# A change to a kernel

A Trainium2 kernel in Tile. Each change is traced through the code before it is run; then its result is given, and at the end why.

## The inputs

From the reference program:

~~~python
kernel_name = 'mk_macaron_d1_jaxref_r4_e3b5d6'
~~~

The reference program's inputs, by name, type and shape:

~~~text
L0_attn_x: float32 [2, 1024, 512]
L0_attn_Wq: float32 [512, 512]
L0_attn_Wk: float32 [512, 512]
L0_attn_Wv: float32 [512, 256]
L0_attn_Wgk1: float32 [512, 16]
L0_attn_Wgk2: float32 [16, 512]
L0_attn_bgk2: float32 [512]
L0_attn_Wg: float32 [512, 256]
L0_attn_Wnorm: float32 [64]
L0_attn_Wo: float32 [256, 512]
L0_ffn_gate_w: float32 [64, 512]
L0_ffn_mask_up_w: float32 [8, 512, 8]
L0_ffn_gate_proj_w: float32 [8, 352, 512]
L0_ffn_up_proj_w: float32 [8, 352, 512]
L0_ffn_down_proj_w: float32 [8, 512, 352]
L0_ffn_inv_map: int32 [8, 8]
~~~

## The kernel

This version passes the check below. Parts that the changes do not touch are left out, as marked.

~~~python
from contextlib import ExitStack, nullcontext
from itertools import chain, islice, repeat
import concourse.bass as bass
import concourse.tile as tile
from concourse import mybir
from concourse._compat import with_exitstack
from concourse.masks import make_identity
F32 = mybir.dt.float32
F32R = mybir.dt.float32r
I32 = mybir.dt.int32
U32 = mybir.dt.uint32
AF = mybir.ActivationFunctionType
ALU = mybir.AluOpType
AX = mybir.AxisListType
PSUM = bass.MemoryType.PSUM
DRAM = bass.MemoryType.DRAM
P = 128
B, L, D = 2, 1024, 512
NT = B * L
NJ = NT // P
KD = D // P
EPS = 1e-5
H, DK, DV, LOW = 4, 128, 64, 16
CH = 64
TA = 256
NBLK = TA // P
NTA = L // TA
GATE_NORM = 16.0
NE, NG, GS, DI = 64, 8, 8, 352
GC = (DI + P - 1) // P
NC = NG * GC
TF = 512
NTT = TF // P
ENDS = (0, NG - 1)
CAP = 1472
TILES = [min(TF, CAP - i) for i in range(0, CAP, TF)]
NYD = len(TILES) * TF
LROW = 32
RING = 5
UNITS = 3
ITEM = UNITS * D
NSTG = 3
NAT = 14
NEG = -3.0e38
TINY = 2.0 ** -126
ORDER = [0, 2, 1, 3]
@with_exitstack
def macaron_kernel(
    ctx: ExitStack,
    tc: tile.TileContext,
    x: bass.AP,
    w_ffn: bass.AP,
    w_att: bass.AP,
    wgk1: bass.AP,
    wgk2: bass.AP,
    bgk2: bass.AP,
    wnorm: bass.AP,
    gate_wT: bass.AP,
    mask_upT: bass.AP,
    mask_up4: bass.AP,
    inv_map: bass.AP,
    out: bass.AP,
):
    nc = tc.nc
    glob = ctx.enter_context(tc.tile_pool(name="glob", bufs=1))
    ring = ctx.enter_context(tc.tile_pool(name="ring", bufs=RING))
    stgp = ctx.enter_context(tc.tile_pool(name="stg", bufs=NSTG))
    xnp = ctx.enter_context(tc.tile_pool(name="xnp", bufs=4))
    sml = ctx.enter_context(tc.tile_pool(name="sml", bufs=2))
    dram = ctx.enter_context(tc.tile_pool(name="dram", bufs=1, space=DRAM))
    psm = ctx.enter_context(tc.tile_pool(name="psm", bufs=3, space=PSUM))
    psp = ctx.enter_context(tc.tile_pool(name="psp", bufs=1, space=PSUM))
    def ctile(shape, name, dtype=F32):
        return glob.tile(shape, dtype, tag=name, name=name)
    def dtile(shape, name):
        return dram.tile(shape, F32, tag=name, name=name)
    def pm():
        return psm.tile([P, D], F32, tag="m", name="pm")
    def pp():
        return psp.tile([P, D], F32, tag="p", name="pp")
    def py(i, shape, name):
        return psp.tile(shape, F32, tag=f"y{i}", name=name)
    xr = x.rearrange("b (n p) d -> (b n) p d", p=P)
    outr = out.rearrange("b (n p) d -> (b n) p d", p=P)
    X = [ctile([P, D], f"X{j}") for j in range(NJ)]
    for j in range(NTT):
        (nc.scalar if j % 2 else nc.sync).dma_start(X[j], xr[j])
    nc.scalar.preload_act_table_set("exp_and_others")
    xn_d = [dtile([P, 2, KD, TF], f"xn_d{t}") for t in range(NT // TF)]
    sm_d = [[dtile([P, TF], f"sm_d{h}_{t}") for t in range(NT // TF)] for h in range(2)]
    lrow_d = [dtile([TF, NG, LROW], f"lrow_d{t}") for t in range(NT // TF)]
    xnr_d = dtile([NT, D], "xnr_d")
    list_d = [
        {g: dtile([NT, LROW], f"list_d{n}_{g}") for g in range(NG) if g not in ENDS}
        for n in range(2)
    ]
    listed_by = {g: [] for g in range(NG)}
    SYNC = mybir.DependencyInfo(mybir.DependencyClass.Sync, mybir.DependencyReason.DATA)
    y_d = [dtile([NYD, D], f"y_d{i}") for i in range(2)]
    mt_d = {c: dtile([P, 2 * P], f"mt_d{c}") for c in range(NC) if c // GC in ENDS}
    ident = ctile([P, P], "ident")
    make_identity(nc, ident)
# ... lines 103 to 107 left out
    before = ctile([P, P], "before")
# ... lines 109 to 116 left out
    most = ctile([1, 1], "most", I32)
    lrow = ctile([P, NTT, NG, LROW], "lrow", F32R)
    mgw = [ctile([P, D], f"mgw{h}", F32R) for h in range(2)]
    mhalf = ctile([P, NBLK * H], "mhalf")
    nc.gpsimd.memset(mhalf, -0.5)
    class Feeder:
        def __init__(self):
# ... lines 124 to 132 left out
            for u, (kind, n, c, _) in enumerate(self.units):
                key = (kind, n, c)
                if key not in self.first:
                    self.first[key] = u
                    self.order.append(key)
                self.last[key] = u
            self.slots = {}
# ... lines 140 to 143 left out
        def load(self):
            u = self.loaded
            if u >= len(self.units) or u - self.split >= NSTG:
                return
            kind, n, c, i = self.units[u]
            src = w_ffn if kind == "f" else w_att
            t = stgp.tile([P, D], F32, tag="stg", name="stg")
            nc.sync.dma_start(t, src[c][:, i * D : (i + 1) * D])
            self.stg[u] = t
            self.loaded += 1
        def step(self):
            u = self.split
            if u >= len(self.units):
                return False
            kind, n, c, i = self.units[u]
            key = (kind, n, c)
            if self.order.index(key) >= self.retired + RING:
                return False
            while self.loaded <= u:
                self.load()
            if u == self.first[key]:
                self.slots[key] = ring.tile([P, 2 * ITEM], F32R, tag="w", name="w")
# ... lines 166 to 169 left out
            hi = t[:, i * D : (i + 1) * D]
            nc.scalar.copy(hi, s)
            sub = nc.gpsimd if u < UNITS or (u < 15 and i == 2) else nc.vector
            queue = pow_first if sub is nc.gpsimd else norm_first
            with tc.issue_after(queue[0].ins) if u < 15 else nullcontext():
                sub.tensor_tensor(t[:, ITEM + i * D : ITEM + (i + 1) * D], s, hi, ALU.subtract)
            self.split += 1
            return True
        def tick(self, n):
            for _ in range(n):
                if not self.step():
                    break
            for _ in range(NSTG):
                self.load()
        def get(self, kind, n, c):
            key = (kind, n, c)
            while self.split <= self.last[key]:
                assert self.step(), key
            return self.slots[key]
        def retire(self):
            self.retired += 1
# ... lines 191 to 201 left out
    ORDER_ONLY = mybir.DependencyInfo(mybir.DependencyClass.NoSync, mybir.DependencyReason.DATA)
    def in_order(i):
        if tables["last"] is not None:
            tc.add_manual_dep(i.ins, tables["last"].ins.name, ORDER_ONLY, reason="table order")
        tables["last"] = i
    def act(out, in_, func, **kw):
        if tables["on"]:
            need = "sigmoid_and_others" if func == AF.Sigmoid else "natural_log_exp_and_others"
            if tables["set"] != need:
                in_order(nc.scalar.preload_act_table_set(need))
                tables["set"] = need
        i = nc.scalar.activation(out, in_, func, **kw)
        if tables["on"]:
            in_order(i)
        else:
            tables["last"] = i
    def attention_setup():
        for half in range(2):
            nc.gpsimd.dma_start(wn[half * 64 : half * 64 + 64], wnorm.unsqueeze(1))
        gk1 = stgp.tile([P, D], F32, tag="stg", name="gk1")[:, 0 : KD * LOW]
        gk1 = gk1.rearrange("p (k n) -> p k n", n=LOW)
        nc.gpsimd.dma_start(gk1, wgk1.rearrange("(k p) n -> p k n", p=P))
        nc.gpsimd.memset(gk1s.bitcast(F32), 0.0)
        for q in range(3):
            nc.gpsimd.tensor_copy(gk1s[:, :, q * 32 : q * 32 + LOW], gk1)
        nc.gpsimd.tensor_tensor(gk1s[:, :, 96 : 96 + LOW], gk1, gk1s[:, :, 0:LOW], ALU.subtract)
        gk2 = stgp.tile([P, D], F32, tag="stg", name="gk2")
        nc.gpsimd.memset(gk2, 0.0)
        for q in range(4):
            nc.gpsimd.dma_start(gk2[q * 32 : q * 32 + LOW], wgk2)
        for q in (0, 2):
            nc.gpsimd.dma_start(gk2[q * 32 + LOW : q * 32 + LOW + 1], bgk2.unsqueeze(0))
        nc.gpsimd.tensor_copy(gk2s, gk2)
        nc.gpsimd.tensor_tensor(gk2s[64:96], gk2[64:96], gk2s[64:96], ALU.subtract)
    def mm3(dst, lh, ll, rh, rl, start, stop):
        nc.tensor.matmul(dst, lh, rh, start=start, stop=False)
        nc.tensor.matmul(dst, lh, rl, start=False, stop=False)
        nc.tensor.matmul(dst, ll, rh, start=False, stop=stop)
    def layernorm_stats(js, after=None):
        n = len(js)
        st = sml.tile([P, n, 6], F32, tag="ln_st", name="ln_st")
        mv = sml.tile([P, n, 2], F32, tag="ln_mv", name="ln_mv")
        for i, j in enumerate(js):
            st_i = nc.vector.bn_stats(st[:, i], X[j])
            if after is not None:
                tc.add_manual_dep(st_i.ins, after.ins.name, ORDER_ONLY, reason="norm order")
            nc.vector.bn_aggr(mv[:, i], st[:, i])
        ve = sml.tile([P, n], F32, tag="ln_ve", name="ln_ve")
        nc.vector.tensor_scalar(ve, mv[:, :, 1], EPS, None, ALU.add)
        rstd = sml.tile([P, n], F32, tag="ln_rstd", name="ln_rstd")
        pow_end[0] = nc.gpsimd.tensor_tensor(rstd, ve, mhalf[:, :n], ALU.pow)
        return mv, rstd
    def normed_T(j, i, mv, rstd, xh, xl, ps, r, keep=False):
        xn = rt.tile([P, D], F32, tag="b2", name="xn", bufs=2)
# ... lines 256 to 261 left out
        for k in range(KD):
            nc.tensor.transpose(pt[:, k], xn[:, k * P : (k + 1) * P], ident)
        s = slice(i * P, (i + 1) * P)
        nc.scalar.copy(xh[:, :, s], pt)
        nc.vector.tensor_tensor(xl[:, :, s], pt, xh[:, :, s], ALU.subtract)
    rt = ctx.enter_context(tc.tile_pool(name="rt", bufs=1))
    def router_setup(setup, gw, idx_i):
        def stile(shape, name, dtype=F32):
            return setup.tile(shape, dtype, tag=name, name=name)
# ... lines 271 to 289 left out
        nc.vector.tensor_scalar(rmask[:, 9:10], q[:, 0:1], 2.0, None, ALU.is_equal)
        for g in (0, 3):
            for a in range(2):
                nc.vector.tensor_scalar(
                    rmask[:, a * 4 + g : a * 4 + g + 1], q[:, 1:2], float(g), rmask[:, 8 + a : 9 + a],
                    ALU.is_equal, ALU.mult,
                )
        nc.vector.tensor_tensor(fold, ident[:, 0:NE], ident[:, NE : 2 * NE], ALU.add)
        idx = stile([NE, NE], "idx")
        nc.vector.tensor_copy(idx, idx_i)
        neg = stile([NE, NE], "neg")
        nc.vector.tensor_scalar(neg, idx, 0.0, float(NE), ALU.is_lt, ALU.mult)
        nc.vector.tensor_tensor(idx, idx, neg, ALU.add)
        nc.vector.tensor_scalar(idx, idx, 0.0, float(NE - 1), ALU.max, ALU.min)
        nc.vector.tensor_scalar(perm, idx, row[0:NE], None, ALU.is_equal)
    def list_setup():
        nc.gpsimd.memset(before, 1.0)
        nc.gpsimd.affine_select(
            out=before, in_=before, compare_op=ALU.is_ge, fill=0.0, base=-1,
            pattern=[[1, P]], channel_multiplier=-1,
        )
        nc.gpsimd.memset(allones, 1.0)
        nc.gpsimd.memset(count, 0.0)
        nc.gpsimd.memset(lrow.bitcast(F32), 0.0)
        ti = rt.tile([P, 2, NJ], I32, tag="ti", name="ti")
        nc.gpsimd.iota(ti[:, 0], pattern=[[P, NJ]], base=0, channel_multiplier=1)
        nc.gpsimd.iota(ti[:, 1], pattern=[[-P, NJ]], base=NT - 1, channel_multiplier=-1)
        nc.gpsimd.tensor_copy(token, ti[:, 0])
        nc.gpsimd.tensor_copy(from_end, ti[:, 1])
    def rows_setup():
        for h in range(2):
            raw = stgp.tile([P, D], F32, tag="stg", name="raw")
            nc.gpsimd.dma_start(raw, mask_up4[h])
            nc.gpsimd.tensor_copy(mgw[h], raw)
            nc.gpsimd.tensor_tensor(raw, raw, mgw[h], ALU.subtract)
            nc.gpsimd.tensor_scalar(raw, raw, rmask[:, 9:10], None, ALU.mult)
            nc.gpsimd.tensor_scalar(mgw[h], mgw[h], rmask[:, 8:9], None, ALU.mult)
            nc.gpsimd.tensor_tensor(mgw[h], mgw[h], raw, ALU.add)
        zero = stgp.tile([P, D], F32, tag="stg", name="zero")
        nc.gpsimd.memset(zero, 0.0)
        for y in y_d:
            nc.gpsimd.dma_start(y[CAP:NYD], zero[0 : NYD - CAP])
    prep_end = [None]
    def prep(t, res, alloc, each=False):
        js = range(t * NTT, (t + 1) * NTT)
        xh = xnp.tile([P, KD, TF], F32R, tag="xn", name="xh")
        xl = xnp.tile([P, KD, TF], F32R, tag="xn", name="xl")
        res["xn"] = (xh, xl)
        stats = None if each else layernorm_stats(js, prep_end[0])
        yield
        for i, j in enumerate(js):
            mv, rstd = layernorm_stats([j]) if each else stats
            normed_T(j, i, mv, rstd, xh, xl, pm() if each else alloc(), 0 if each else i, True)
            yield
        nc.sync.dma_start(xn_d[t][:, 0], xh.bitcast(F32))
        nc.sync.dma_start(xn_d[t][:, 1], xl.bitcast(F32))
        pl = alloc()
        for n, xx in enumerate((xh, xl)):
            for k in range(KD):
                nc.tensor.matmul(
                    pl, gws[:, k].rearrange("p a e -> p (a e)"), xx[:, k],
                    start=(n == 0 and k == 0), stop=(n == 1 and k == KD - 1),
                )
        lgT = rt.tile([P, TF], F32, tag="b2", name="lgT", bufs=2)
        nc.scalar.copy(lgT, pl)
        yield
        pl = alloc()[:, 0 : NTT * NE].rearrange("p (i e) -> p i e", e=NE)
        for i in range(NTT):
            nc.tensor.matmul(pl[:, i], lgT[:, i * P : (i + 1) * P], fold, start=True, stop=True)
        lg = rt.tile([P, NTT, NE], F32, tag="lg", name="lg")
        nc.vector.tensor_copy(lg, pl)
        yield
        mx = sml.tile([P, NTT, 8], F32, tag="mx", name="mx")
        rest = rt.tile([P, NTT, NE], F32, tag="rest", name="rest")
        for i in range(NTT):
            nc.vector.max(mx[:, i], lg[:, i])
            nc.vector.match_replace(rest[:, i], mx[:, i], lg[:, i], NEG)
        ex = rt.tile([P, NTT, NE], F32, tag="ex", name="ex")
        nc.vector.tensor_tensor(ex, lg, mx[:, :, 0:1].to_broadcast([P, NTT, NE]), ALU.subtract)
        act(ex, ex, AF.Exp)
        yield
        ssum = sml.tile([P, NTT], F32, tag="ssum", name="ssum")
        nc.vector.tensor_reduce(ssum, ex, AX.X, ALU.add)
        rsum = sml.tile([P, NTT], F32, tag="rsum", name="rsum")
# ... lines 374 to 382 left out
        wT = rt.tile([NE, TF], F32, tag="b2", name="wT", bufs=2)
        nc.scalar.copy(wT, pw)
        yield
        pf = alloc()[:, 0 : NTT * NE].rearrange("p (i e) -> p i e", e=NE)
        for i in range(NTT):
            nc.tensor.matmul(pf[:, i], wT[:, i * P : (i + 1) * P], perm, start=True, stop=True)
        fl = rt.tile([P, NTT * NG, GS], F32, tag="lg", name="fl")
        nc.vector.tensor_copy(fl, pf.rearrange("p i (g s) -> p (i g) s", s=GS))
        es = rt.tile([P, NTT * NG, GS], F32, tag="rest", name="es")
        act(es, fl, AF.Exp)
        sc = sml.tile([P, NTT * NG], F32, tag="sc", name="sc")
# ... lines 394 to 399 left out
        gs = sml.tile([P, NTT * NG], F32, tag="gs", name="gs")
        nc.vector.tensor_reduce(gs, es, AX.X, ALU.add)
        em = sml.tile([P, NTT * NG], F32, tag="em", name="em")
# ... lines 403 to 414 left out
        for h in range(2):
# ... lines 416 to 422 left out
            if h == 0:
                sm = res["sm"] = rt.tile([P, TF], F32R, tag="sm", name="sm", bufs=2)
            else:
                sm = rt.tile([P, TF], F32, tag="b2", name="sm", bufs=2)
            nc.scalar.copy(sm, ph)
            nc.sync.dma_start(sm_d[h][t], sm.bitcast(F32))
            yield
    def place(n, t, alloc):
        o = ORDER.index(t) * NTT
        blk = slice(t * NTT, (t + 1) * NTT)
        sel = sml.tile([P, NTT, NG], F32, tag="sel", name="sel")
        nc.vector.tensor_scalar(sel, sh[:, blk], 0.0, None, ALU.is_gt)
# ... lines 435 to 447 left out
        un = sml.tile([P, NTT, NG], F32, tag="un", name="un")
# ... lines 449 to 454 left out
        nc.vector.tensor_copy(place_i[:, blk], place_f[:, blk])
        nc.vector.tensor_scalar(un, place_f[:, blk], float(CAP), None, ALU.min)
        nc.vector.tensor_copy(yrow_i[:, blk], un)
        if t == ORDER[-1]:
            mf = sml.tile([1, 1], F32, tag="mf", name="mf")
# ... lines 460 to 466 left out
    def indirect(**kw):
        i = nc.gpsimd.indirect_dma_start(**kw)
        if indirects[0] is not None:
            tc.add_manual_dep(i.ins, indirects[0].ins.name, ORDER_ONLY, reason="order")
        indirects[0] = i
        return i
    def to_list(n, g, j, rows):
        i = indirect(
            out=list_d[n][g][:, :],
            out_offset=bass.IndirectOffsetOnAxis(ap=place_i[:, j, g : g + 1], axis=0),
            in_=rows, in_offset=None,
        )
        for o in listed_by[g]:
            tc.declare_no_dep(i.ins, o.ins, reason="other rows of the list")
        listed_by[g].append(i)
    def ffn(n, res0, filler, last):
        first = n == 0
        with ExitStack() as es:
            kr = es.enter_context(tc.tile_pool(name=f"kr{n}", bufs=2, reuse_waits="tile"))
            kf = es.enter_context(tc.tile_pool(name=f"kf{n}", bufs=2, reuse_waits="tile"))
            fill = []
            def slot():
                for it, k in fill:
                    for _ in range(k):
                        next(it, None)
            def drain():
                for it, _ in fill:
                    for _ in it:
                        pass
            pend = []
            steps = [0]
            for g in listed_by:
                listed_by[g] = []
            def chunk(w, nt, xh, xl, mt=None, sm=None):
                wk = w.rearrange("p (h u) -> p h u", h=2)
                si = steps[0]
                steps[0] += 1
                s = slice(0, nt)
                for half in range(2):
                    ps = py(2 * si + half, [P, D], "pgu") if first and si < 2 else pm()
                    ps = ps[:, s]
                    for k in range(KD):
                        o = k * 256 + half * P
                        mm3(
                            ps, wk[:, 0, o : o + P], wk[:, 1, o : o + P], xh[:, k, s], xl[:, k, s],
                            k == 0, mt is None and k == KD - 1,
                        )
                    if mt is not None:
                        nc.tensor.matmul(
                            ps, mt[:, half * P : half * P + P], sm, start=False, stop=True
                        )
                    if half == 0:
                        a = kf.tile([P, TF], F32, tag="a", name="a")
                        act(a[:, s], ps, AF.Sigmoid)
                        nc.vector.tensor_tensor(a[:, s], a[:, s], ps, ALU.mult)
                    else:
                        nc.vector.tensor_tensor(a[:, s], a[:, s], ps, ALU.mult)
                        ah = kr.tile([P, TF], F32R, tag="ah", name="ah")
                        nc.scalar.copy(ah[:, s], a[:, s])
                        al = kr.tile([P, TF], F32R, tag="al", name="al")
                        nc.vector.tensor_tensor(al[:, s], a[:, s], ah[:, s], ALU.subtract)
                    slot()
                return ah, al
            def down():
                if not pend:
                    return
                c, w, nt, ah, al, d, retire, end = pend.pop()
                i = c % GC
                if i == 0:
                    d["y"] = [py(b, [P, D], "y") for b in range(NTT)]
                for b in range(NTT):
                    s = slice(b * P, min(nt, (b + 1) * P))
                    mm3(
                        d["y"][b][0 : s.stop - s.start], ah[:, s], al[:, s], w[:, 2 * D : 3 * D],
                        w[:, ITEM + 2 * D : ITEM + 3 * D], i == 0, i == GC - 1,
                    )
                if retire:
                    feeder.retire()
                if i == GC - 1:
                    end(d["y"])
            def run(c, nt, d, mt, retire, end):
                w = feeder.get("f", n, c)
                ah, al = chunk(w, nt, d["xn"][0], d["xn"][1], mt, d.get("sm"))
                down()
                pend.append((c, w, nt, ah, al, d, retire, end))
                slot()
                if c % GC == GC - 1:
                    drain()
                feeder.tick(UNITS)
            def load_mu(kd, h):
                t = [
                    kd.tile([P, D], F32, tag="xr", name=f"mu_{a}", bufs=3 if h == 0 else 2).bitcast(F32R)
                    for a in "hl"
                ]
                src = mu[:, :, h * 32 : h * 32 + 32].rearrange("p k (g s) -> p k g s", s=GS)
                hi, lo = (v.rearrange("p (k g q s) -> p k g q s", g=4, q=4, s=GS) for v in t)
                for q in range(4):
                    nc.vector.tensor_copy(hi[:, :, :, q], src)
                    nc.vector.tensor_tensor(lo[:, :, :, q], src, hi[:, :, :, q], ALU.subtract)
                return t
            def make_mt(c, mus, w):
                g = (c // GC) % 4
                pt = (pm() if c < GC else pp())[:, 0 : 2 * P]
                for i, (a, half) in enumerate(((0, 0), (0, 1), (1, 0))):
                    for k in range(KD):
                        nc.tensor.matmul(
                            pt, mus[a][:, k * P : (k + 1) * P],
                            w[:, half * ITEM + k * 256 : half * ITEM + k * 256 + 256],
                            start=(i == 0 and k == 0), stop=(i == 2 and k == KD - 1),
                        )
                mt = kr.tile([P, 2 * P], F32R, tag="mt", name="mt", bufs=GC)
                nc.scalar.copy(mt, pt)
                lo = kf.tile([P, D], F32, tag="row", name="mtl", bufs=4)[:, 0 : 2 * P]
                nc.vector.tensor_tensor(lo, pt, mt, ALU.subtract)
                nc.vector.tensor_scalar(lo, lo, rmask[:, 4 + g : 5 + g], None, ALU.mult)
                nc.vector.scalar_tensor_tensor(mt, mt, rmask[:, g : g + 1], lo, ALU.mult, ALU.add)
                nc.sync.dma_start(mt_d[c], mt.bitcast(F32))
                return mt
            def load_mt(c):
                mt = kr.tile([P, 2 * P], F32R, tag="mt", name="mt", bufs=GC)
                nc.sync.dma_start(mt.bitcast(F32), mt_d[c])
                return mt
            def load_tile(t, h):
                xh = xnp.tile([P, KD, TF], F32R, tag="xn", name="xh")
                xl = xnp.tile([P, KD, TF], F32R, tag="xn", name="xl")
                nc.sync.dma_start(xh.bitcast(F32), xn_d[t][:, 0])
                nc.sync.dma_start(xl.bitcast(F32), xn_d[t][:, 1])
                sm = rt.tile([P, TF], F32R, tag="sm", name="sm", bufs=2)
                nc.sync.dma_start(sm.bitcast(F32), sm_d[h][t])
                return {"xn": (xh, xl), "sm": sm}
            def add_dense(g, t):
                def end(y):
                    for b in range(NTT):
                        j = t * NTT + b
                        nc.vector.scalar_tensor_tensor(
                            X[j], y[b], sh[:, j, g : g + 1], X[j], ALU.mult, ALU.add
                        )
                        if g == ENDS[-1]:
                            last(j)
                return end
            def load_list(g, t):
                d = {}
                for i in range(NTT):
                    j = t * NTT + i
                    if i == 0:
                        lr = kr.tile([P, NTT, LROW], F32, tag="lr", name="lr")
                        nc.sync.dma_start(
                            lr, lrow_d[t].rearrange("(i p) g c -> g p i c", p=P)[g]
                        )
                    to_list(n, g, j, lr[:, i])
                    yield
            def lists(g):
                return chain.from_iterable(load_list(g, t) for t in ORDER)
            def paced(steps, at):
                for i in range(at[-1] + 1):
                    for _ in range(at.count(i)):
                        next(steps, None)
                    yield
            def bring(g, j, d, ks):
                h, q = divmod(g, 4)
                nt = TILES[j]
                lt = ks.tile([P, NTT, LROW], F32R, tag="lt", name="lt")
                ld = nc.sync.dma_start(
                    lt.bitcast(F32),
                    list_d[n][g][j * TF : (j + 1) * TF].rearrange("(b p) c -> p b c", p=P),
                )
                for i in listed_by[g]:
                    tc.add_manual_dep(ld.ins, i.ins.name, SYNC, reason="list")
                ids = sml.tile([P, NTT], I32, tag="ids", name="ids")
                nc.gpsimd.tensor_copy(ids, lt.bitcast(F32)[:, :, 3 * GS])
                part = slice(q * LROW, q * LROW + LROW)
                xr = {}
                def gather(b):
                    xr[b] = ks.tile([P, D], F32, tag="xr", name="xr", bufs=3)
                    indirect(
                        out=xr[b][:, :], out_offset=None, in_=xnr_d[:, :],
                        in_offset=bass.IndirectOffsetOnAxis(ap=ids[:, b : b + 1], axis=0),
                    )
                def masked(b):
                    ps = pm()
                    nc.tensor.matmul(
                        ps, lm[part, b * P : (b + 1) * P], mgw[h][part], start=True, stop=True
                    )
                    nc.vector.tensor_tensor(xr[b], xr[b], ps, ALU.add)
                def turn(b):
                    s = slice(b * P, min(nt, (b + 1) * P))
                    m = s.stop - s.start
                    pt = pp().rearrange("p (k s) -> p k s", k=KD)
                    for k in range(KD):
                        nc.tensor.transpose(
                            pt[:, k, 0:m], xr[b][0:m, k * P : (k + 1) * P], ident[0:m, 0:m]
                        )
                    nc.scalar.copy(xh[:, :, s], pt[:, :, 0:m])
                    nc.vector.tensor_tensor(xl[:, :, s], pt[:, :, 0:m], xh[:, :, s], ALU.subtract)
                yield
                gather(0)
                gather(1)
                pl = pp()
                for b in range(NTT):
                    nc.tensor.matmul(
                        pl[0:LROW, b * P : (b + 1) * P], lt[:, b], identr, start=True, stop=True
                    )
                lm = ks.tile([P, TF], F32R, tag="lm", name="lm", bufs=1)
                nc.scalar.copy(lm[part], pl[0:LROW])
                xh = xnp.tile([P, KD, TF], F32R, tag="xn", name="xh")
                xl = xnp.tile([P, KD, TF], F32R, tag="xn", name="xl")
                d["xn"] = (xh, xl)
                yield
                yield
                masked(0)
                gather(2)
                yield
                for b in range(NTT):
                    if b + 1 < NTT:
                        masked(b + 1)
                    turn(b)
                    if b + 3 < NTT:
                        gather(b + 3)
                    yield
            def store_y(g, j):
                def end(y):
                    for b in range(NTT):
                        r = j * TF + b * P
                        m = min(P, TILES[j] - b * P)
                        yb = kf.tile([P, D], F32, tag="yb", name="yb", bufs=NTT)
                        nc.scalar.copy(yb[0:m], y[b][0:m])
                        nc.sync.dma_start(y_d[g % 2][r : r + m], yb[0:m])
                return end
            def add_list(g):
                todo = []
                for t in ORDER:
                    for i in range(NTT):
                        j = t * NTT + i
                        yg = kf.tile([P, D], F32, tag="row", name="yg", bufs=4)
                        indirect(
                            out=yg[:, :], out_offset=None, in_=y_d[g % 2][:, :],
                            in_offset=bass.IndirectOffsetOnAxis(ap=yrow_i[:, j, g : g + 1], axis=0),
                        )
                        todo.append((j, yg))
                        if len(todo) > 3:
                            add(g, *todo.pop(0))
                        yield
                while todo:
                    add(g, *todo.pop(0))
                    yield
            def add(g, j, yg):
                nc.vector.scalar_tensor_tensor(
                    X[j], yg, sh[:, j, g : g + 1], X[j], ALU.mult, ALU.add
                )
            def overflow():
                TO = 2 * P
                with tc.If(nc.values_load(most[0:1, 0:1], min_val=0, max_val=NT) > CAP), \
                        tc.tile_pool(name=f"ov{n}", bufs=1) as ov:
                    so = ov.tile([P, NJ, NG], F32, name="so")
                    nc.vector.scalar_tensor_tensor(so, place_f, float(CAP), sh, ALU.is_ge, ALU.mult)
                    w = [kf.tile([P, D], F32, tag="row", name="w", bufs=4) for _ in range(UNITS)]
                    mc = kf.tile([P, D], F32, tag="row", name="mc", bufs=4)
                    mc = mc.rearrange("p (k c) -> p k c", k=KD)
                    mt = ov.tile([P, 2 * P], F32, name="mt")
                    rows = ov.tile([P, 1], F32, name="rows")
                    xs, xl = (
                        [
                            kf.tile([P, D], F32, tag="yb", name="xo", bufs=NTT)
                            .rearrange("p (k s) -> p k s", s=TO)
                            for _ in range(2)
# ... lines 732 to 734 left out
                    sm = rt.tile([P, TF], F32, tag="b2", name="sm", bufs=2)[:, 0:TO]
                    a = kf.tile([P, TF], F32, tag="a", name="a")[:, 0:TO]
                    for c in range(GC, NC - GC):
                        g = c // GC
                        h, q = divmod(g, 4)
                        if c % GC == 0:
                            nc.vector.tensor_scalar(
                                rows, rgroup, float(q), rmask[:, 8:9], ALU.is_equal, ALU.mult
# ... lines 743 to 758 left out
                        for i in range(NT // TO):
                            t, o = divmod(i * TO, TF)
                            nc.sync.dma_start(sm, sm_d[h][t][:, o : o + TO])
                            for k in range(2):
                                xk = slice(2 * k, 2 * k + 2)
                                nc.sync.dma_start(xs[k], xn_d[t][:, 0, xk, o : o + TO])
                                nc.sync.dma_start(xl[k], xn_d[t][:, 1, xk, o : o + TO])
# ... lines 766 to 780 left out
                            for b in range(TO // P):
# ... lines 782 to 789 left out
                                )
            sparse = [(g, j) for g in range(1, NG - 1) for j in range(len(TILES))]
            data = dict(res0)
            ks_stack = ExitStack()
            ks = ks_stack.enter_context(tc.tile_pool(name=f"ks{n}", bufs=2, reuse_waits="tile"))
            if first:
                with tc.issue_after(norm_first[0].ins):
                    mus = load_mu(ks, 0)
            mts = {}
            listed = paced(lists(2), [0, 2, 4, 6, 9, 11, 13, 15, 18, 19, 20, 21, 22, 23, 24, 25])
            for i, t in enumerate(ORDER):
                d, data = data, {}
                del fill[:]
                if i == 0:
                    fill.append((place(n, t, pp), 2))
                if i + 1 < len(ORDER):
                    fill.append((chain(prep(ORDER[i + 1], data, pp), place(n, ORDER[i + 1], pp)), 2))
                else:
                    fill.append((bring(1, 0, data, ks), 1))
                if i:
                    fill.append((islice(listed, 3 * GC), 1))
                for c in range(GC):
                    if first and i == 0:
                        mts[c] = make_mt(c, mus, feeder.get("f", n, c))
                        for j in range(ORDER[c + 1] * NTT, (ORDER[c + 1] + 1) * NTT):
                            nc.sync.dma_start(X[j], xr[j])
                    elif i == 0:
                        mts[c] = load_mt(c)
                    if first and i == 1 and c == 0:
                        with tc.issue_after(pow_end[0].ins):
                            rows_setup()
                    run(c, TF, d, mts[c], i == len(ORDER) - 1, add_dense(0, t))
            def last_mt(c):
                cc = (NG - 1) * GC + c
                mts[c] = make_mt(cc, mus, feeder.get("f", n, cc)) if first else load_mt(cc)
            LISTED = [0, 1, 2, 3, 6, 9, 12, 15, 18, 20, 21, 22, 23, 24, 25, 26]
            for i, (g, j) in enumerate(sparse):
                d, data = data, {}
                del fill[:]
                if i + 1 < len(sparse):
                    fill.append((bring(*sparse[i + 1], data, ks), 1))
                if j == 0:
                    added = chain(repeat(None, 4), add_list(g - 1) if g > 1 else iter(()))
                    listed = iter(())
                    if g + 2 < NG - 1:
                        listed = paced(lists(g + 2), LISTED)
                fill.append((islice(added, 3 * GC if j < len(TILES) - 1 else None), 1))
                fill.append((islice(listed, 3 * GC), 1))
                if first and (g, j) == (1, 1):
                    with tc.issue_after(pow_end[0].ins):
                        attention_setup()
                if i == len(sparse) - 1:
                    data = load_tile(ORDER[0], 1)
                    ks_stack.close()
                    if first:
                        kd = es.enter_context(tc.tile_pool(name="kd", bufs=1, reuse_waits="tile"))
                        mus = load_mu(kd, 1)
                for c in range(GC):
                    if i == len(sparse) - 1 and c:
                        last_mt(c - 1)
                    run(g * GC + c, TILES[j], d, None, j == len(TILES) - 1, store_y(g, j))
            overflow()
            g = NG - 1
            last_mt(GC - 1)
            added = paced(
                add_list(g - 1), [4, 4, 5, 5, 6, 6, 7, 8, 9, 10, 11, 12, 13, 14, 15, 16, 17, 18, 19]
            )
            for i, t in enumerate(ORDER):
                d, data = data, {}
                del fill[:]
                fill.append((islice(added, 3 * GC), 1))
                if i + 1 < len(ORDER):
                    data = load_tile(ORDER[i + 1], 1)
                else:
                    fill.append((filler, 1))
                for c in range(GC):
                    run(g * GC + c, TF, d, mts[c], i == len(ORDER) - 1, add_dense(g, t))
            down()
    groups = [(b, g) for g in range(NTA) for b in range(B)]
    def blocks(n):
        b, g = groups[n]
        return [(b * L + g * TA) // P + i for i in range(NBLK)]
    atiles = {}
    def front(n):
        js = blocks(n)
        mv, rstd = layernorm_stats(js)
        xt = xnp.tile([P, 2, KD, TA], F32R, tag="xn", name="xt")
        d = atiles[n] = {"xt": xt}
        yield
# ... lines 879 to 888 left out
        lr = sml.tile([P, TA], F32R, tag="lr", name="lr")
# ... lines 890 to 893 left out
    def attention(filler):
        with ExitStack() as es:
            aw = es.enter_context(tc.tile_pool(name="aw", bufs=1, reuse_waits="tile"))
            ka = es.enter_context(tc.tile_pool(name="ka", bufs=2, reuse_waits="tile"))
            cmask = aw.tile([P, P], F32, tag="cmask", name="cmask")
            nc.gpsimd.memset(cmask, 1.0)
            nc.gpsimd.affine_select(
                out=cmask, in_=cmask, compare_op=ALU.is_ge, fill=0.0, base=0,
                pattern=[[1, P]], channel_multiplier=-1,
            )
            reset = aw.tile([P, TA // CH, CH], F32, tag="reset", name="reset")
# ... lines 905 to 907 left out
            at_sb = [aw.tile([P, NBLK, P], F32, tag=f"at{i}", name=f"at{i}") for i in range(2)]
            off_sb = [aw.tile([P, NBLK, 2], F32, tag=f"off{i}", name=f"off{i}") for i in range(2)]
# ... lines 910 to 912 left out
            def unit(u):
                w = feeder.get("a", 0, u // UNITS)
                o = (u % UNITS) * D
                return w[:, o : o + D], w[:, ITEM + o : ITEM + o + D]
            state = {}
            hd = {}
            nn = len(groups)
            nm = nn * H
            def kt_(name, tag, bufs, shape=(P, TA)):
                return ka.tile(list(shape), F32, tag=tag, name=name, bufs=bufs)
            def zgates(m):
# ... lines 924 to 931 left out
                nc.scalar.activation(ta, pz, AF.Abs)
                nc.vector.tensor_scalar(kd, pz, 0.0, None, ALU.min)
                act(ta, ta, AF.Exp, scale=-1.0)
                act(ta, ta, AF.Ln, bias=1.0)
# ... lines 936 to 949 left out
            def qk(m, a):
# ... lines 951 to 953 left out
                for k in range(KD):
                    wh, wl = unit(a * KD + k)
                    s = slice(h * DK, (h + 1) * DK)
                    mm3(ps, wh[:, s], wl[:, s], xt[:, 0, k], xt[:, 1, k], k == 0, k == KD - 1)
                d = hd[m]
                if a == 0:
                    nc.vector.scalar_tensor_tensor(d["qe"], ps, DK ** -0.5, d["qe"], ALU.mult, ALU.mult)
                else:
                    nc.vector.tensor_tensor(d["kd"], d["kd"], ps, ALU.mult)
            def vg(n, i):
# ... lines 964 to 969 left out
                ps = pm()
                s = slice(i * P, (i + 1) * P)
                for k in range(KD):
                    wh, wl = unit(2 * KD + k)
                    mm3(ps, xt[:, 0, k, s], xt[:, 1, k, s], wh, wl, k == 0, k == KD - 1)
                nc.scalar.copy(d["vg"][:, i].rearrange("p a d -> p (a d)"), ps)
            def gate(n):
                d = atiles[n]
                sg = kt_("sg", "sg", 1, (P, NBLK, H * DV))
                act(sg, d["sg"], AF.Sigmoid)
                nc.vector.tensor_tensor(d["sg"], d["sg"], sg, ALU.mult)
            def scores(m):
# ... lines 982 to 985 left out
                kt = kt_("kt", "kt", 2, (P, NBLK, P))
                nc.scalar.copy(kt, pt)
                d["kt"] = kt
                pa = py(2, [P, NBLK, P], "pa")
                for i in range(NBLK):
                    s = slice(i * P, (i + 1) * P)
                    nc.tensor.matmul(pa[:, i], d["kd"][:, s], d["qe"][:, s], start=True, stop=True)
                at = at_sb[m % 2]
# ... lines 994 to 997 left out
            def states(m):
# ... lines 999 to 1008 left out
                for i in range(NBLK):
                    so = state.get((b, h))
                    sn = kt_("st", f"st{b}{h}", 2, (P, DV))
                    if so is None:
                        nc.vector.tensor_copy(sn, ps[:, i])
                    else:
                        nc.vector.tensor_scalar(
                            sp[:, i], so[0], so[1], d["ee"][:, i, 0:1], ALU.mult, ALU.mult
# ... lines 1017 to 1038 left out
            def norm(n):
                t = atiles[n]
                po = t["o"].rearrange("p i d -> p (i d)")
                sq = rt.tile([P, D], F32, tag="b2", name="sq", bufs=2)
                nc.scalar.activation(sq, po, AF.Square)
                ms = sml.tile([P, NBLK * H], F32, tag="ms", name="ms")
                nc.vector.tensor_reduce(ms, sq.rearrange("p (a d) -> p a d", d=DV), AX.X, ALU.add)
                nc.vector.tensor_scalar(ms, ms, 1.0 / DV, EPS, ALU.mult, ALU.add)
                r = sml.tile([P, NBLK * H], F32, tag="rs", name="rs")
# ... lines 1048 to 1056 left out
            def outT(n):
                t = atiles[n]
                pt = py(2, [P, D], "pot") if n == nn - 1 else pm()
                pt = pt.rearrange("p (i a s) -> p i a s", i=NBLK, a=2)
                for i in range(NBLK):
                    for a in range(2):
                        nc.tensor.transpose(pt[:, i, a], t["sg"][:, i, a * P : (a + 1) * P], ident)
                oh = ka.tile([P, NBLK, 2, P], F32R, tag="oh", name="oh", bufs=1)
                ol = ka.tile([P, NBLK, 2, P], F32R, tag="ol", name="ol", bufs=1)
                nc.scalar.copy(oh, pt)
                nc.vector.tensor_tensor(ol, pt, oh, ALU.subtract)
                t["oh"], t["ol"] = oh, ol
            def proj(n, i):
                t = atiles[n]
                ps = pm() if n < nn - 1 else (pp(), py(3, [P, D], "pproj"))[i]
                for a in range(2):
                    wh, wl = unit(12 + a)
                    mm3(ps, t["oh"][:, i, a], t["ol"][:, i, a], wh, wl, a == 0, a == 1)
                j = blocks(n)[i]
                nc.vector.tensor_tensor(X[j], X[j], ps, ALU.add)
# ... lines 1077 to 1079 left out
            def adv(n, k):
                if n < nn:
                    if n not in fr:
                        fr[n] = front(n)
                    for _ in range(k):
                        next(fr[n], None)
# ... lines 1086 to 1142 left out
    with tc.tile_pool(name="setup", bufs=1, reuse_waits="tile") as setup:
        gw = setup.tile([P, KD, NE], F32, tag="gw", name="gw")
        nc.scalar.dma_start(gw, gate_wT.rearrange("(k p) e -> p k e", p=P))
        nc.scalar.dma_start(mu, mask_upT.rearrange("(k p) e -> p k e", p=P))
        idx_i = setup.tile([NE, NE], I32, tag="idx_i", name="idx_i")
        nc.scalar.dma_start(idx_i, inv_map.rearrange("g s -> (g s)").partition_broadcast(NE))
        pre = prep(ORDER[0], res, pp, True)
        for _ in range(1 + NTT):
# ... lines 1151 to 1155 left out
        for _ in pre:
# ... lines 1157 to 1161 left out
def kernel(**inputs):
# ... lines 1163 to 1166 left out
    def chunks_T(w):
        return w.reshape(NC, P, KD, P).transpose(0, 3, 2, 1)
    def rows(w):
        return w.reshape(-1, P, w.shape[1]).transpose(1, 0, 2)
    def columns(w):
        return np.concatenate([w, np.zeros((NG, GC * P - DI, D), w.dtype)], axis=1)
    gu = np.stack(
        [chunks_T(columns(a[f"L0_ffn_{m}_proj_w"])) for m in ("gate", "up")], axis=3
# ... lines 1175 to 1183 left out
    layout = {
# ... lines 1185 to 1193 left out
        "mask_up4": np.tile(
# ... lines 1195 to 1200 left out
    for name, v in layout.items():
        v = np.ascontiguousarray(v)
        arrays[f"in_{name}"] = v
        args.append(
            nc.dram_tensor(f"in_{name}", v.shape, mybir.dt.from_np(v.dtype), kind="ExternalInput").ap()
        )
    out = nc.dram_tensor("out_x", (B, L, D), F32, kind="ExternalOutput").ap()
    with tile.TileContext(nc) as tc:
        macaron_kernel(tc, *args, out)
    r = run_bass_kernel_spmd(nc, [arrays], core_ids=[0])
    return r.results[0]["out_x"]
~~~

## The check

Each version is built for the chip and then run in the instruction-level simulator with its race detector on. The run must end, and the outputs must be finite and agree with the reference within bounds. A version can fail by a data race, a semaphore race, a deadlock, NaN or inf, wrong values, a read of memory that it has not written, or a refusal by the build. The simulator fills memory that was never written with NaN and refuses most reads of bytes that still belong to an earlier tile. Tile gives a tile its slot at its first write; tiles of one tag take their slots in the order in which the code first writes them, while other ready work may be reordered; a deadlock over slots is found when the kernel is built.

## Change 1, to the kernel above

~~~diff
--- before.py
+++ after.py
@@ -32,7 +32,7 @@
 TF = 512
 NTT = TF // P
 ENDS = (0, NG - 1)
-CAP = 1472
+CAP = 640
 TILES = [min(TF, CAP - i) for i in range(0, CAP, TF)]
 NYD = len(TILES) * TF
 LROW = 32
@@ -328,7 +328,9 @@
         zero = stgp.tile([P, D], F32, tag="stg", name="zero")
         nc.gpsimd.memset(zero, 0.0)
         for y in y_d:
-            nc.gpsimd.dma_start(y[CAP:NYD], zero[0 : NYD - CAP])
+            for r in range(CAP, NYD, P):
+                m = min(P, NYD - r)
+                nc.gpsimd.dma_start(y[r : r + m], zero[0:m])
     prep_end = [None]
     def prep(t, res, alloc, each=False):
         js = range(t * NTT, (t + 1) * NTT)
@@ -527,6 +529,8 @@
                         nc.vector.tensor_tensor(al[:, s], a[:, s], ah[:, s], ALU.subtract)
                     slot()
                 return ah, al
+            def blocks_of(nt):
+                return [(b, slice(b * P, min(nt, b * P + P))) for b in range(-(-nt // P))]
             def down():
                 if not pend:
                     return
@@ -534,8 +538,7 @@
                 i = c % GC
                 if i == 0:
                     d["y"] = [py(b, [P, D], "y") for b in range(NTT)]
-                for b in range(NTT):
-                    s = slice(b * P, min(nt, (b + 1) * P))
+                for b, s in blocks_of(nt):
                     mm3(
                         d["y"][b][0 : s.stop - s.start], ah[:, s], al[:, s], w[:, 2 * D : 3 * D],
                         w[:, ITEM + 2 * D : ITEM + 3 * D], i == 0, i == GC - 1,
@@ -649,7 +652,7 @@
                     )
                     nc.vector.tensor_tensor(xr[b], xr[b], ps, ALU.add)
                 def turn(b):
-                    s = slice(b * P, min(nt, (b + 1) * P))
+                    s = blocks_of(nt)[b][1]
                     m = s.stop - s.start
                     pt = pp().rearrange("p (k s) -> p k s", k=KD)
                     for k in range(KD):
@@ -662,12 +665,13 @@
                 gather(0)
                 gather(1)
                 pl = pp()
-                for b in range(NTT):
+                for b, _ in blocks_of(nt):
                     nc.tensor.matmul(
                         pl[0:LROW, b * P : (b + 1) * P], lt[:, b], identr, start=True, stop=True
                     )
                 lm = ks.tile([P, TF], F32R, tag="lm", name="lm", bufs=1)
-                nc.scalar.copy(lm[part], pl[0:LROW])
+                nl = len(blocks_of(nt)) * P
+                nc.scalar.copy(lm[part, 0:nl], pl[0:LROW, 0:nl])
                 xh = xnp.tile([P, KD, TF], F32R, tag="xn", name="xh")
                 xl = xnp.tile([P, KD, TF], F32R, tag="xn", name="xl")
                 d["xn"] = (xh, xl)
@@ -676,18 +680,19 @@
                 masked(0)
                 gather(2)
                 yield
-                for b in range(NTT):
-                    if b + 1 < NTT:
+                nb = len(blocks_of(nt))
+                for b in range(nb):
+                    if b + 1 < nb:
                         masked(b + 1)
                     turn(b)
-                    if b + 3 < NTT:
+                    if b + 3 < nb:
                         gather(b + 3)
                     yield
             def store_y(g, j):
                 def end(y):
-                    for b in range(NTT):
+                    for b, s in blocks_of(TILES[j]):
                         r = j * TF + b * P
-                        m = min(P, TILES[j] - b * P)
+                        m = s.stop - s.start
                         yb = kf.tile([P, D], F32, tag="yb", name="yb", bufs=NTT)
                         nc.scalar.copy(yb[0:m], y[b][0:m])
                         nc.sync.dma_start(y_d[g % 2][r : r + m], yb[0:m])
@@ -834,7 +839,7 @@
                     if g + 2 < NG - 1:
                         listed = paced(lists(g + 2), LISTED)
                 fill.append((islice(added, 3 * GC if j < len(TILES) - 1 else None), 1))
-                fill.append((islice(listed, 3 * GC), 1))
+                fill.append((islice(listed, 3 * GC if j < len(TILES) - 1 else None), 1))
                 if first and (g, j) == (1, 1):
                     with tc.issue_after(pow_end[0].ins):
                         attention_setup()
~~~

### Trace

1. The diff, hunk by hunk.
- `CAP = 640`: `TILES` becomes [512, 128], `NYD` 1024, and `sparse` 12 entries instead of 18. The overflow threshold and the row clamp in `place` follow `CAP`.
- `rows_setup`: the zero rows of `y_d` are stored in pieces of at most 128 rows.
- `blocks_of(nt)`: new helper, list of (block, slice).
- `down`: loops over real blocks only; tags `y0`..`y3`.
- `turn`, the `pl`/`lm` lines and the `masked`/`turn` loop in `bring`: real blocks only; tags `p`, `lm`, `xr`, `xn`.
- `store_y`: real blocks only; tag `yb`.
- `listed`: drained in full at the last tile of each group.

2. Zero rows. `range(640, 1024, 128)` gives r = 640, 768, 896, with m = 128 each time. `zero` has 128 partitions, so each source is in range and the stores cover y rows 640..1023. The old single line would have asked for 384 partitions; the loop removes that. `store_y` covers rows 0..511 and 512..639. All 1024 rows are written, and row `CAP` = 640 is zero and never overwritten.

3. `blocks_of`. For nt=512: ceil 4, slices 0:128, 128:256, 256:384, 384:512. For nt=128: one pair (0, 0:128). Does the old form break at nt=128? Block 1 would give slice(128,128), empty; the new loops avoid it in every place where `nt` bounds a block. The name is defined in `ffn` before any call and is visible to `down`, `bring` and `store_y`.

4. `bring` for j=1. `list_d[n][g][512:1024]` is a 512-row load from a tensor of `NT`=2048 rows. `ids` takes all four columns. Are rows 512..1023 written? `to_list` scatters one row for each token, 16 blocks of 128; the exact places come from `place`, partly left out, but the `from_end` table counts the unselected tokens from the other end, and the passing code loads rows up to 1535. The new range lies inside that one.

5. Still in j=1: `gather(0)`, `gather(1)` and later `gather(2)` run, though only block 0 is used. `xr[1]` and `xr[2]` are written and never read. Do they hold their slots? Their only accessor is the gather, so the release depends on that DMA alone; the next bring's gathers reuse the three slots after those completions. `ids[:, 1:2]` and `ids[:, 2:3]` hold valid token numbers, so the index is in range. No wait is lost.

6. `pl` gets one matmul, columns 0:128; `nl` = 128, so the copy reads `pl[0:LROW, 0:128]`, exactly the written part. `masked(0)` reads `lm[part, 0:128]`, written. `nb` = 1: `masked(1)` is skipped, `turn(0)` writes `xh[:, :, 0:128]` and `xl` likewise, and `gather(3)` is skipped. For j=0, nb = 4: masked 1, 2, 3 come before turns 0, 1, 2 and `gather(3)` follows `turn(0)` and precedes `masked(3)`. Every read has its write.

7. `chunk` with nt=128: `ps[:, 0:128]`, operands `xh[:, k, 0:128]`, `a`, `ah` and `al` over 0:128. `down` reads `ah[:, 0:128]` and writes `d["y"][0][0:128]`. The three chunks i = 0, 1, 2 start at i == 0 and stop at i == 2 in one bank, so the accumulation group is complete. `d["y"][1..3]` are created and never written; a slot is taken only at a first write, so banks `y1`..`y3` stay with whoever writes next. `store_y` reads `y[0]` only. Closed by `for b, s in blocks_of(TILES[j])`.

8. Generator pace. A tile gives 3 chunks × 3 `slot()` calls = 9 steps and then `drain()`. `bring` yields 8 times for j=0, 5 for j=1; both are exhausted. With two tiles a group has 18 steps, while `LISTED` runs to position 26. Would lists of g+2 be cut off? At j=1 `islice(listed, None)` lets `drain` finish them. For g=1, `lists(3)` ends in tile (1,1), and `bring(3,0)` is made in the fill of tile (2,1), so `listed_by[3]` is complete before its SYNC edges are added. For g=4, `lists(6)` ends in (4,1), and `bring(6,0)` runs in (5,1). This hunk closes the fault that the shorter `TILES` would have made.

9. `added`: four empty steps, sixteen gathers, three trailing adds; 9 at j=0 and the rest at j=1. Is y of the last group stored before the first gather? In (g,0), c=0, the chunk makes two slots, then `down()` emits `store_y(g-1, 1)`, then slot 3. The first gather is step 5. Closed by `repeat(None, 4)`. `y_d[g % 2]` is rewritten from (g,1), c=0; `add_list(g-2)` was drained in (g-1,1).

10. Slots of tag `row` (4) at (6,1) when `last_mt(0)` writes `mtl`: 12 steps are done, so 8 gathers and 5 adds are emitted, 3 `yg` outstanding. `mtl` takes the fourth slot and is read by vector instructions right after. `mtl` needs the weights of key 21 and `mus`, neither of which waits for a later gather, so no cycle. The drain ends all `yg` before `overflow()` takes its four `row` tiles.

11. Feeder. A chunk is retired at `j == len(TILES) - 1`, now j=1, still once per key. At (6,1), c=1, retired is 18, and key 21 < 18+5. For key 22 it is 19+5, for key 23 it is 20+5. The assertion in `get` holds. `attention_setup` at (1,1) now sits in the last tile of group 1, so the staged units ahead of `gk1` are freed sooner than before.

12. Overflow. Are more than 640 tokens selected in some group? `nc.vector.max` keeps 8 of 64 logits; groups hold 8, so an even spread touches a group for about two thirds of 2048 tokens, roughly 1390. Hence `most > CAP` is very probably true, and the If body runs. Numbers: a token with place ≥ 640 reads y row min(place, 640) = 640, zero, so `add` adds nothing; `so` holds its `sh` exactly where `place_f >= CAP`. Each token is counted once, and place 640 goes to overflow while 639 goes to the list. Unselected tokens have `sh` 0 in both.

13. The overflow body works on all tokens with `xn_d` hi and lo, `sm_d[h][t]`, and groups 1..6 by `range(GC, NC - GC)`; these DRAM tiles are all written in `prep`. Its `xs`/`xl` take four `yb` slots; the last `store_y` is emitted after it by the pending `down`, as one block now. The y accumulator left open across the If is `y0` alone, fewer than before. Parts of the body are left out, so its arithmetic cannot be settled here.

14. Weighing. No printed line yields a missing write, an out-of-range access or a slot cycle. The riskiest new access is the gather of y row 640 for overflow tokens, closed by the zero stores over rows 640..1023, together with `is_ge` on the same `CAP`. The remaining risk is the If body, now probably executed, with its unseen lines. The forecast is a pass.

Verdict before the run: it passes the check (chance of passing: 74 in 100).

### Result

The version passed the check.

## Why change 1 passed

A near version produced NaN or inf:

~~~text
NonfiniteError: list_d0_3_118 has 10112 nan elements, 61.71875%
~~~

From that version to this one:

~~~diff
--- before.py
+++ after.py
@@ -840,5 +840,5 @@
                         listed = paced(lists(g + 2), LISTED)
                 fill.append((islice(added, 3 * GC if j < len(TILES) - 1 else None), 1))
-                fill.append((islice(listed, 3 * GC), 1))
+                fill.append((islice(listed, 3 * GC if j < len(TILES) - 1 else None), 1))
                 if first and (g, j) == (1, 1):
                     with tc.issue_after(pow_end[0].ins):
~~~

It holds because every row that `bring` loads from a list has been scattered before. With `CAP = 640` a group has 2 tiles, so `3 * GC` = 9 list steps per tile give 18, while `LISTED` runs to position 26. Only 0, 1, 2, 3, 6, 9, 12 and 15 lie below 18: 8 of 16 `to_list` calls. At the next group `listed` is reassigned and the rest is lost. The line that keeps it right is `islice(listed, 3 * GC if j < len(TILES) - 1 else None)`: on the last tile `drain` runs the remaining eight.

The near version differs in that line alone. Its message fits: `list_d0_3` is filled by `lists(3)` during group 1, and 10112 NaN elements at 61.71875% make 16384 = 512 × 32, one list load of `bring`; tiles 0 and 1 both load 512 rows, and the message does not say which of the two it names. At `LROW` 32 that is 316 rows unwritten and 196 written.

In the kernel before the change, `CAP` 1472 gave 3 tiles and 27 steps, exactly positions 0 to 26, so the fixed budget sufficed. The SYNC edges order the load only after scatters already in `listed_by[g]`; they cannot supply a missing one. The rule comes from the code and the check's NaN fill.

On a chip. No chip run of this version is shown, and a pass in the simulator leaves that open.

The trace in hindsight. Step 8 decided it: 18 steps against position 26, drained at j=1, with `lists(3)` complete before `bring(3,0)`. The near run confirms that step.

Step 12's "roughly 1390", hence "very probably true" for the If, is a guess about routing computed in left-out lines. The message does not speak against it. Half the blocks, 1024 tokens, were scattered; at that rate about 695 are selected, and if selected tokens take the rows from 0 up, they fill the first 512 rows and about 183 of the next 512. If the load named is that of tile 1, its 196 written rows mean 708 selected, close to that figure and already above 640; if it is that of tile 0, only 196 were selected. So the message fits step 12 but does not prove it. Whether the If body ran is not shown, and its arithmetic stays unseen; steps 4 and 13 also lean on left-out lines. Step 14 ranked the y row 640 gather as riskiest, though the near version broke at the lists.

To carry over. When a change cuts the number of tiles per group, recount every generator paced by slots per tile against its last position, and check that the remainder is drained before the iterator is replaced and its output is loaded.
